# A change to a kernel

A Trainium2 kernel in Tile. Each change is traced through the code before it is run; then its result is given, and at the end why.

## The kernel

This version passes the check below. Parts that the changes do not touch are left out, as marked.

~~~python
from contextlib import ExitStack
from itertools import islice
import concourse.bass as bass
import concourse.tile as tile
from concourse import mybir
from concourse.masks import make_identity
from concourse._compat import with_exitstack
F32 = mybir.dt.float32
F16 = mybir.dt.float16
FP8 = mybir.dt.float8e4
I32 = mybir.dt.int32
AF = mybir.ActivationFunctionType
OP = mybir.AluOpType
AX = mybir.AxisListType
LN_EPS = 1e-5
L1_SLOPE = 0.01
L3_ALPHA = 0.2
L3_NEG = -1.0e12
C_OFF = 320
C_DIAG = 480
S_SCALE = 256.0
SUM_MAX = 1.0e30
LN_MAX = 11.5
LANES = ("m", "a", "c")
N_SCRATCH = {"m": 5, "a": 4, "c": 5}
N_ROW = {"m": 2, "a": 2, "c": 1}
N_HID = 6
MORE_OFF = 4
MORE_DIAG = 0
MAIN_US = 243.0
FIRST_US = 118.0
# ... lines 32 to 34 left out
def tile_four_gnn_layers(
    ctx: ExitStack,
    tc: tile.TileContext,
    x: bass.AP,
    adj: bass.AP,
    w0: bass.AP,
    b0: bass.AP,
    w1: bass.AP,
    b1: bass.AP,
    we1: bass.AP,
    be1: bass.AP,
    we2: bass.AP,
    be2: bass.AP,
    wu1: bass.AP,
    bu1: bass.AP,
    wu2: bass.AP,
    bu2: bass.AP,
    gamma: bass.AP,
    beta: bass.AP,
    w3: bass.AP,
    a3: bass.AP,
    out: bass.AP,
):
    nc = tc.nc
    B, N, D = x.shape
    P = 128
    T = N // P
    HALF = 512
    NH = N // HALF
    L = we1.shape[0]
    KB = wu1.shape[2] // P
    G = 32
    J = P // G
    Q = T // NH
    CK_OFF = (C_OFF + P - 1) // P
    CK_DIAG = (C_DIAG + P - 1) // P
    TAIL = C_OFF % P
    assert 2 * TAIL == P
    assert D == P and N % HALF == 0
# ... lines 74 to 144 stand in the diff
            for v in (we1_sb[:, l], be1_sb[:, l : l + 1]):
                nc.vector.tensor_scalar(v, v, unit[:, i, l : l + 1], None, op0=OP.mult)
    def flat(t):
        return t.rearrange("p t d -> p (t d)")
    def over_t(v, n=T):
# ... lines 150 to 161 stand in the diff
            tag, bufs = self.banks[self.turn_of % len(self.banks)]
            self.turn_of += 1
            return self.psum.tile([P, HALF], F32, tag=tag, name=name, bufs=bufs)
        def halves(self, name):
            for h in range(NH):
                ps = self.one(f"{name}_{h}").rearrange("p (t d) -> p t d", d=P)
                yield range(h * Q, (h + 1) * Q), ps
        def spread(self, src, name):
            n = src.shape[1]
            bn = self.small([P, T, 6], "bn", f"bn_{name}")[:, :n]
            for t in range(n):
                nc.vector.bn_stats(bn[:, t], src[:, t])
            st = self.small([P, 4, T], "stat", f"st_{name}")[:, :, :n]
            nc.vector.tensor_add(st[:, 0], bn[:, :, 1], bn[:, :, 4])
            nc.vector.tensor_sub(st[:, 1], bn[:, :, 1], bn[:, :, 4])
            nc.vector.tensor_add(st[:, 2], bn[:, :, 2], bn[:, :, 5])
            nc.vector.scalar_tensor_tensor(
                st[:, 1], st[:, 1], D / 4.0, st[:, 1], op0=OP.mult, op1=OP.mult
            )
            nc.vector.tensor_add(st[:, 1], st[:, 1], st[:, 2])
            nc.vector.tensor_scalar(st[:, 1], st[:, 1], 1.0 / D, LN_EPS, op0=OP.mult, op1=OP.add)
# ... lines 183 to 185 left out
        def normal(self, src, dst, func, name):
            rstd, mean, less = self.spread(src, name)
            nc.vector.scalar_tensor_tensor(less, mean, -1.0, rstd, op0=OP.mult, op1=OP.mult)
            for t in range(T):
                nc.scalar.activation(
                    dst[:, t], src[:, t], func, scale=rstd[:, t : t + 1], bias=less[:, t : t + 1]
                )
        def transposed(self, src, name, dst=None):
            dst = self.scratch(f"hT_{name}") if dst is None else dst
            for ts, ps in self.halves(f"tp_{name}"):
                for i, t in enumerate(ts):
                    nc.tensor.transpose(ps[:, i], src[:, t], ident)
# ... lines 198 to 203 left out
        def by_node(self, hT, w, name):
            for ts, ps in self.halves(f"bn_{name}"):
                for i, t in enumerate(ts):
                    nc.tensor.matmul(ps[:, i], hT[:, t], w, start=True, stop=True)
                yield slice(ts[0], ts[-1] + 1), ps
# ... lines 209 to 213 left out
        def neighbours(self, mat, z, name):
            ps = self.one(f"nb_{name}")[:, :D]
# ... lines 216 to 218 left out
        def both(self, hT, w, name):
            for t in range(0, hT.shape[1], 2):
                ps = self.one(f"bb_{name}_{t}").rearrange("p (t v d) -> p t v d", v=2, d=D)
# ... lines 222 to 226 left out
                yield slice(t, t + 2), ps
        def layer0_own(self, xt, name):
            hT = self.pre_ln(xt, f"0_{name}")
            z = self.scratch(f"z0_{name}")
            own = self.scratch(f"own_{name}")
            for sl, ps in self.both(hT, wT[:, 0:2], f"0_{name}"):
                nc.scalar.activation(z[:, sl], ps[:, :, 1], AF.Copy)
                nc.vector.tensor_add(own[:, sl], ps[:, :, 0], over_t(b0_bc, 2))
            return z, own
        def layer0_tile(self, t, mat, z, own, rdeg, name):
            ps = self.neighbours(mat, z, f"0_{name}_{t}")
            nc.vector.scalar_tensor_tensor(
                own[:, t], ps, rdeg[:, t : t + 1], own[:, t], op0=OP.mult, op1=OP.add
            )
        def layer0_end(self, xt, own):
            nc.vector.scalar_tensor_tensor(xt, own, 0.0, xt, op0=OP.max, op1=OP.add)
        def layer1(self, xt, strip, rdeg, name):
            hT = self.pre_ln(xt, f"1_{name}")
            yield 6
            z = self.scratch(f"z1_{name}")
            for sl, ps in self.by_node(hT, wT[:, 2], f"z1_{name}"):
                nc.scalar.activation(z[:, sl], ps, AF.Copy)
            o = self.scratch(f"o1_{name}")
            for t in range(T):
                ps = self.neighbours(strip(t), z, f"1_{name}_{t}")
                nc.vector.scalar_tensor_tensor(
                    o[:, t], ps, rdeg[:, t : t + 1], b1_bc, op0=OP.mult, op1=OP.add
                )
                yield 2
            nc.vector.scalar_tensor_tensor(o, o, L1_SLOPE, o, op0=OP.mult, op1=OP.max)
            nc.vector.tensor_add(xt, xt, o)
        def update(self, l, xf, xfT, msgT, dst, name):
            h2 = flat(self.scratch(f"h2s_{name}")).rearrange("p (k n) -> p k n", k=KB)
            for kb in range(KB):
                ps = self.one(f"h2_{name}_{kb}")
                for i, src in enumerate((xfT, msgT)):
                    nc.tensor.matmul(
                        ps, wu1_sb[:, l, i, kb * P : (kb + 1) * P], src,
# ... lines 265 to 267 left out
                yield 2
# ... lines 269 to 275 left out
            yield 2
            ps = self.one(f"tx_{name}").rearrange("p (t d) -> p t d", d=P)
            for t in range(Q):
                nc.tensor.transpose(ps[:, t], new[:, t], ident)
            nc.vector.tensor_add(dst, ps, xf)
            yield 1
            rstd, mean, _ = self.spread(dst, f"y_{name}")
            for t in range(Q):
                nc.vector.tensor_scalar(
                    dst[:, t], dst[:, t], mean[:, t : t + 1], rstd[:, t : t + 1],
                    op0=OP.subtract, op1=OP.mult,
                )
            yield 2
            nc.vector.tensor_mul(dst, dst, over_t(rows["gamma"][:, l], Q))
            nc.vector.tensor_add(dst, dst, over_t(rows["beta"][:, l], Q))
            yield 1
        def weights(self, e, at, total, name):
# ... lines 293 to 295 left out
            nmax = self.small([P, 1], "nmax", f"nmax_{name}")
            nc.vector.tensor_reduce(nmax, e, axis=AX.X, op=OP.max, negate=True)
            nc.scalar.activation(e, e, AF.Exp, bias=nmax, accum_out=total)
        def sums_seen(self, rsum, name):
            pass
        def layer3(self, xt, row, name):
            hT = self.pre_ln(xt, f"3_{name}")
            yield 6
            wh = self.scratch(f"wh_{name}")
            for sl, ps in self.by_node(hT, w3_sb, f"wh_{name}"):
                nc.scalar.activation(wh[:, sl], ps, AF.Copy)
            whT = self.scratch(f"whT_{name}")
            self.by_feature(hT, w3_sb, whT, f"whT_{name}")
            ps = self.one(f"wh1_ps_{name}")
            for t in range(T):
                nc.tensor.matmul(ps[:, t : t + 1], whT[:, t], a3_sb[:, 0:1], start=True, stop=True)
            wh1 = self.small([P, T], "wh1", f"wh1_{name}")
            nc.vector.tensor_copy(wh1, ps[:, :T])
            wh2 = self.scratch(f"wh2_{name}")
            self.by_feature(whT, a2_bc, wh2, f"wh2_{name}")
            wh2 = flat(wh2)
            yield 8
            o = self.scratch(f"o3_{name}")
            rsum = self.small([P, 2, T], "rsum", f"rsum_{name}")
            for t in range(T):
                at = row(t)
                own = at[:, t * P : (t + 1) * P]
                nc.vector.tensor_add(own, own, ident)
# ... lines 324 to 327 left out
                self.weights(e, at, rsum[:, 0, t : t + 1], f"{name}_{t}")
                attT = self.scratch(f"attT_{name}_{t}")
                for ks, ps in self.halves(f"attT_ps_{name}_{t}"):
                    for i, k in enumerate(ks):
                        nc.tensor.transpose(ps[:, i], e[:, k * P : (k + 1) * P], ident)
# ... lines 333 to 336 left out
                yield 5
# ... lines 338 to 340 left out
            nc.scalar.activation(neg, neg, AF.Exp)
            nc.vector.scalar_tensor_tensor(o, o, 0.0, neg, op0=OP.max, op1=OP.add)
            nc.vector.scalar_tensor_tensor(xt, o, -1.0, xt, op0=OP.add, op1=OP.add)
    OFF = [(t, s) for t in range(T) for s in range(t + 1, T)]
    BUCKETS = OFF + [(s, s) for s in range(T)]
    INDEX = {ts: i for i, ts in enumerate(BUCKETS)}
    RUNS = (
        ((3, 0, 3), (1, 0, 1)), ((2, 0, 2), (7, 4, 6)),
        ((4, 0, 4),), ((5, 0, 4),), ((6, 0, 4),), ((7, 0, 4),),
        ((6, 4, 6), (7, 6, 7), (5, 4, 5)),
    )
    GROUPS = [tuple((t, s) for s, lo, hi in g for t in range(lo, hi)) for g in RUNS]
    DIAG = [tuple((s, s) for s in range(h * Q, (h + 1) * Q)) for h in range(NH)]
    GROUPS = [DIAG[0], *GROUPS, DIAG[1]]
    SECOND = min(k for k, g in enumerate(GROUPS) if any(max(tu) >= Q for tu in g))
    FIRST = max(k for k, g in enumerate(GROUPS) if any(min(tu) < Q for tu in g))
    assert sorted(sum(GROUPS, ())) == sorted(BUCKETS)
# ... lines 358 to 364 stand in the diff
            nc.vector.scalar_tensor_tensor(e, e, L3_ALPHA, e, op0=OP.mult, op1=OP.max)
            nc.scalar.activation(e, e, AF.Exp)
            nc.vector.scalar_tensor_tensor(
                e, at, 0.0, e, op0=OP.is_gt, op1=OP.mult, accum_out=total
            )
        def sums_seen(self, rsum, name):
            seen = self.small([P, T], "seen", f"seen_{name}")
            nc.vector.tensor_tensor(seen, rsum[:, 0], rsum[:, 1], op=OP.max)
            nc.vector.tensor_scalar(seen, seen, SUM_MAX, None, op0=OP.is_le)
            one = self.small([P, 1], "seen1", f"seen1_{name}")
            nc.vector.tensor_reduce(one, seen, axis=AX.X, op=OP.min)
            nc.vector.tensor_tensor(self.fine, self.fine, one, op=OP.min)
    class Edges:
        def __init__(self, stack):
            self.work = stack.enter_context(tc.tile_pool(name="work", bufs=2))
            self.con = stack.enter_context(tc.tile_pool(name="con", bufs=1))
            self.hot = stack.enter_context(tc.tile_pool(name="hot", bufs=1))
            self.dram = stack.enter_context(
                tc.tile_pool(name="dram", bufs=2, space=bass.MemoryType.DRAM)
            )
            self.psum = stack.enter_context(
                tc.tile_pool(name="psum", bufs=1, space=bass.MemoryType.PSUM)
            )
            own = {"m": ("pre", 2), "a": ("a", 1), "c": ("c", 1)}
            self.m, self.a, self.c = (
                Lane(self.work, v, N_SCRATCH[v], self.psum, [own[v]]) for v in LANES
            )
# ... lines 392 to 398 stand in the diff
        def acc(self, h, name):
            ps = self.psum.tile([P, HALF], F32, tag=f"acc{h}", name=name)
            nc.tensor.matmul(ps, self.zero16, self.iota2, start=True, stop=True)
            return ps
        def constants(self):
            con = self.con
            self.eye16 = con.tile([P, P], F16, name="eye16")
            nc.vector.tensor_copy(self.eye16, ident)
            self.zero16 = con.tile([P, P], F16, name="zero16")
            nc.vector.memset(self.zero16, 0.0)
            self.ones16 = con.tile([P, 1], F16, name="ones16")
            nc.vector.memset(self.ones16, 1.0)
            self.iota2 = con.tile([P, HALF], F16, name="iota2")
            self.tri2 = con.tile([P, P], F16, name="tri2")
            self.low2 = con.tile([P, P], F16, name="low2")
            odd = con.tile([P, CK_DIAG], F32, name="odd")
            i0 = self.a.scratch("i0").bitcast(I32)[:, :Q]
            nc.gpsimd.iota(i0, pattern=[[2, HALF]], base=0, channel_multiplier=0)
            nc.vector.tensor_copy(self.iota2, i0)
            i1 = self.a.scratch("i1").bitcast(I32)[:, 0]
            nc.gpsimd.iota(i1, pattern=[[1, P]], base=0, channel_multiplier=-1)
            nc.vector.tensor_scalar(self.low2, i1, 0.0, 2.0, op0=OP.is_gt, op1=OP.mult)
            nc.vector.tensor_add(self.tri2, self.low2, ident)
            i2 = self.a.scratch("i2").bitcast(I32)[:, 0, :CK_DIAG]
            nc.gpsimd.iota(i2, pattern=[[2 * P, CK_DIAG]], base=1, channel_multiplier=2)
            nc.vector.tensor_copy(odd, i2)
            iota_off = con.tile([P, CK_OFF * P], F16, name="iota_off")
            nc.vector.tensor_copy(iota_off[:, :C_OFF], self.iota2[:, :C_OFF])
            nc.vector.tensor_copy(iota_off[:, C_OFF:], self.iota2[:, C_OFF - TAIL : C_OFF])
            odd_off = con.tile([P, CK_OFF], F32, name="odd_off")
            nc.vector.tensor_copy(odd_off, odd[:, :CK_OFF])
            last = odd_off[TAIL:, CK_OFF - 1 : CK_OFF]
# ... lines 431 to 436 stand in the diff
            self.be2 = con.tile([P, L], F32, name="be2_s")
# ... lines 438 to 455 stand in the diff
            for l in range(1, L):
                nc.vector.scalar_tensor_tensor(
                    lim[:, l : l + 1], top[:, l - 1, 0:1], LN_MAX, top[:, l - 1, 1:2],
                    op0=OP.mult, op1=OP.add,
                )
            mag = self.a.scratch("mag")[:, : 2 * L].rearrange("p (l h) d -> p l h d", h=2)
            nc.scalar.activation(mag, we1_sb, AF.Abs)
            ps = self.a.one("bound")
            for l in range(L):
                for h in range(2):
                    nc.tensor.matmul(
                        ps[:, 2 * l + h : 2 * l + h + 1], mag[:, l, h], lim[:, l : l + 1],
                        start=True, stop=True,
                    )
            bnd = work.tile([P, L], F32, tag="end", name="bnd")
            nc.vector.tensor_reduce(
                bnd, ps[:, : 2 * L].rearrange("p (l h) -> p l h", h=2), axis=AX.X, op=OP.add
            )
            nc.scalar.activation(lim, be1_sb, AF.Abs)
            nc.vector.tensor_add(bnd, bnd, lim)
            ps = self.a.one("bound_t")
            nc.tensor.transpose(ps[:L, :P], bnd, ident)
# ... lines 478 to 486 left out
            for i in range(2):
                nc.vector.tensor_scalar(
                    sel[:, i], ident[:L, :L], exp[:, 1 + i : 2 + i], None, op0=OP.mult
                )
            ones = work.tile([L, P], F32, tag="rank", name="ones")
            nc.vector.memset(ones, 1.0)
            ps = self.a.one("unit")
            nc.tensor.matmul(
                ps[:, : 2 * L], ones, sel.rearrange("k i l -> k (i l)"), start=True, stop=True
            )
            nc.vector.tensor_copy(unit.rearrange("p i l -> p (i l)"), ps[:, : 2 * L])
            scale_layer(0)
            self.be1 = self.con.tile([P, L, D], F32, name="be1_rows")
            for l in range(L):
                turn = self.a.scratch(f"turn_{l}")[:, 0]
                nc.vector.tensor_copy(turn, be1_sb[:, l : l + 1].to_broadcast([P, P]))
                ps = self.a.one(f"be1_{l}")
                nc.tensor.transpose(ps[:, :P], turn, ident)
                nc.vector.tensor_copy(self.be1[:, l], ps[:, :P])
        def load(self, lane, src, name):
            r = self.row(lane, name)
# ... lines 508 to 514 stand in the diff
            copy = self.dram.tile([P, T, P], F32, tag=tag, name=name)
            nc.sync.dma_start(copy, t)
            return copy
        def back(self, t, copy):
            nc.sync.dma_start(t, copy)
            return t
        def first(self, b):
            s = self.next = Batch()
            lane, name = self.a, f"{b}"
            xt = self.work.tile([P, T, D], F32, tag="x", name=f"x_{b}")
            nc.sync.dma_start(xt, x[b].rearrange("(t p) d -> p t d", p=P))
            z, own = lane.layer0_own(xt, name)
            yield 8
            s.adjT = self.dram.tile([N, N], F32, tag="adjT", name=f"adjT_{b}")
            has = self.work.tile([P, len(BUCKETS), P], FP8, tag="has", name=f"has_{b}", bufs=1)
            deg = self.work.tile([P, 2, T], F32, tag="deg", name=f"deg_{b}")
            rdeg = deg[:, 1]
            for t in range(T):
# ... lines 533 to 536 left out
                ct = self.load("a", self.columns(adj[b], t), f"ct_{b}_{t}")
                turned = lane.scratch(f"tn_{b}_{t}")
                nc.scalar.activation(turned, at, AF.Copy, accum_out=deg[:, 0, t : t + 1])
                nc.vector.reciprocal(rdeg[:, t : t + 1], deg[:, 0, t : t + 1])
                for ks, ps in lane.halves(f"tn_{b}_{t}"):
                    for i, k in enumerate(ks):
                        nc.tensor.transpose(ps[:, i], at[:, k], ident)
                    nc.scalar.activation(turned[:, ks[0] : ks[-1] + 1], ps, AF.Copy)
                nc.sync.dma_start(self.columns(s.adjT, t), turned)
                parts = [(INDEX[t, t], t, t + 1)]
                if t + 1 < T:
                    parts.append((INDEX[t, t + 1], t + 1, T))
# ... lines 549 to 553 left out
                yield 2
                lane.layer0_tile(t, ct, z, own, rdeg, name)
                yield 2
            lane.layer0_end(xt, own)
            self.count(s, has, name)
            yield 2
            yield from lane.layer1(
                xt, lambda t: self.load("a", self.columns(s.adjT, t), f"l1_{b}_{t}"), rdeg, name
            )
            s.xf = self.work.tile([P, T, D], F32, tag="xf0", name=f"xf0_{b}", bufs=1)
            s.xT = self.kept(lane.pre_ln(xt, f"2_{name}", dst=s.xf), "xT", f"xT0_{b}")
            s.x = self.kept(xt, "x", f"xk_{b}")
            yield 6
            yield from self.build(s, has, name)
        def count(self, s, has, name):
# ... lines 569 to 576 left out
            s.mid = self.work.tile([P, nb], F32, tag="mid", name=f"mid_{name}")
# ... lines 578 to 580 left out
            nc.vector.scalar_tensor_tensor(
                s.mid, po[:, :nb], -1.0, s.wid, op0=OP.mult, op1=OP.subtract
            )
            nc.vector.tensor_sub(end, s.cnt, s.mid)
            top = self.work.tile([P, 2], F32, tag="top", name=f"top_{name}")
            nc.vector.tensor_reduce(top[:, 0:1], end[:, :no], axis=AX.X, op=OP.max)
            nc.vector.tensor_reduce(top[:, 1:2], end[:, no:], axis=AX.X, op=OP.max)
            nc.vector.tensor_tensor(self.most, self.most, top, op=OP.max)
        def hot_tile(self, what, t, u, n, name):
            kind, bufs = ("d", T + MORE_DIAG) if t == u else ("o", len(OFF) + MORE_OFF)
            return self.hot.tile(
                [P, n], FP8, tag=f"{what}{kind}", name=f"{what}_{name}", bufs=bufs
            )
        def rows_hot(self, s, t, u, name):
            ck, i = slots(t, u)[1], INDEX[t, u]
            far = self.work.tile([P, HALF], F16, tag="far", name=f"far_{name}")
            nc.scalar.activation(
                far[:, : ck * P], self.iota[t == u][:, : ck * P], AF.Abs, bias=s.mid[:, i : i + 1]
            )
            on = self.hot_tile("on", t, u, ck * P, name)
            nc.vector.tensor_scalar(
                on, far[:, : ck * P], s.wid[:, i : i + 1], None, op0=OP.is_le, saturate=False
            )
            return on
        def turned(self, hot, ck, name):
            ps = self.a.one(name)
            for k in range(ck):
                nc.tensor.matmul(
                    ps[:, k * P : (k + 1) * P], hot[:, k * P : (k + 1) * P], self.eye16,
                    start=True, stop=True,
                )
# ... lines 612 to 617 stand in the diff
                for i, tu in enumerate(grp):
                    b = INDEX[tu]
                    nc.tensor.matmul(
                        pr[:, i], self.low2, s.cnt[:, b : b + 1].to_broadcast([P, P]),
                        start=True, stop=False,
                    )
                    nc.tensor.matmul(pr[:, i], has[:, b], self.tri2, start=False, stop=True)
                rank = self.work.tile([P, Q, P], F16, tag="rank", name=f"rank_{name}_{g}")
                nc.scalar.activation(rank, pr, AF.Copy)
                for i, (t, u) in enumerate(grp):
                    nm = f"{name}_{t}_{u}"
                    on = self.rows_hot(s, t, u, nm)
                    pn = self.turned(on, ck, f"pn_{nm}")
                    onT = self.hot_tile("onT", t, u, ck * P, nm)
                    nc.scalar.activation(onT, pn[:, : ck * P], AF.Copy, saturate=False)
                    pq = self.a.one(f"pq_{nm}").rearrange("p (k m) -> p k m", m=P)
                    for k in range(ck):
# ... lines 635 to 638 left out
                    nc.vector.tensor_tensor(
                        omT.rearrange("p (k m) -> p k m", m=P), pq[:, :ck],
                        self.odd[t == u][:, :, None].to_broadcast([P, ck, P]),
# ... lines 642 to 644 left out
                    om = self.hot_tile("om", t, u, c, nm)
                    nc.scalar.activation(om, pm[:, :c], AF.Copy, saturate=False)
                    s.on[t, u], s.om[t, u] = on, om
# ... lines 648 to 650 left out
                    yield 1.3
        def split(self, lane, l, h, xfT, name):
            self.parts[h] = parts = self.work.tile(
                [P, 2, Q, 2, D], F16, tag=f"part{h}", name=f"part_{name}_{h}", bufs=1
            )
            for sl, ps in lane.both(xfT, we1_sb[:, l], f"{name}_{h}"):
                nc.vector.tensor_add(ps[:, :, 1], ps[:, :, 1], over_t(self.be1[:, l], 2))
                nc.scalar.activation(parts[:, 0, sl], ps, AF.Copy)
                nc.vector.tensor_sub(parts[:, 1, sl], ps, parts[:, 0, sl])
                yield 1
        def round(self, s, l, name, before, after):
            msg = self.msg = [self.acc(0, f"msg_{name}_0"), None]
            self.late, parts, beside = [], [], before
            old, new = None, self.Group(self, s, l, 0, msg, name)
            def behind(i):
                if i == 0 and old:
                    old.scores()
                    parts.extend((old, part) for part in range(Q))
                elif parts:
                    g, part = parts.pop(0)
                    g.scatter(part)
                if len(self.late) > 1:
                    self.late.pop(0)()
            def flush():
# ... lines 675 to 680 stand in the diff
                    new = self.Group(self, s, l, k + 1, msg, name)
                if k == SECOND:
                    yield from beside
                    msg[1] = self.acc(1, f"msg_{name}_1")
                for i in range(Q):
                    g.gather(i)
                    if i == 0 and parts:
                        h, part = parts.pop(0)
                        h.scatter(part)
                    behind(i)
                    g.dots()
                    yield 2.8
                    if (k, i) == (FIRST + 2, 1):
                        flush()
                        beside = after()
                    yield from islice(beside, 2)
                g.ends()
                old = g
            for i in range(Q + 2):
                behind(i)
                yield 1
                yield from islice(beside, 2)
            flush()
            yield from beside
        class Group:
            def __init__(self, path, s, l, k, msg, name):
                self.path, self.s, self.l, self.xf, self.msg = path, s, l, s.xf, msg
                self.grp, self.name = GROUPS[k], f"{name}_{k}"
# ... lines 709 to 715 left out
                for i, (t, u) in enumerate(self.grp):
                    if i and self.grp[i - 1] == (t - 1, u):
                        self.runs[-1][1] = i + 1
                    else:
                        self.runs.append([i, i + 1])
            def load_adj(self):
                adjT = self.s.adjT
                self.adj = self.path.row("m", f"adj_{self.name}")
# ... lines 724 to 739 left out
            def gather(self, i):
                path, c = self.path, self.c
                t, u = self.grp[i]
                on, om = self.s.on[t, u], self.s.om[t, u]
                for d in range(self.nd):
                    pre = path.m.one(f"pre_{self.name}_{i}_{d}")
                    for v, node, hot in ((d, t, on), (1 - d, u, om)):
                        for k in range(2):
                            nc.tensor.matmul(
                                pre[:, :c], path.parts[node // Q][:, k, node % Q, v], hot[:, :c],
                                start=(hot is on and k == 0),
                                stop=(hot is om and k == 1),
                            )
                    if not self.diag:
                        hid = path.work.tile(
                            [P, 2, C_OFF], F16, tag="hid", name=f"hid_{self.name}_{i}_{d}", bufs=N_HID
# ... lines 756 to 764 left out
                    nc.vector.scalar_tensor_tensor(
                        hid[:, 1, :c], pre[:, :c], 0.0, hid[:, 0, :c], op0=OP.max, op1=OP.subtract
                    )
                    self.hid.append(hid)
            def dots(self):
                if self.sc is None:
                    self.sc = self.path.bank("sc", f"sc_{self.name}")
                while len(self.hid) - self.done >= J:
                    r = self.done // J
                    order = [(1, J - 1)] + [(0, g) for g in range(J)] + [(1, g) for g in range(J - 1)]
                    with ExitStack() as behind:
                        for n, (v, g) in enumerate(order):
                            ins = nc.tensor.matmul(
                                self.sc[g * G : (g + 1) * G, : self.c],
                                self.path.slide[:, self.l, G - 1 - r : 2 * G - 1 - r],
# ... lines 780 to 786 left out
            def ends(self):
                row, once = self.path.srow, self.c if self.diag else self.c - TAIL
                parts = [(row[:, :once], self.sc[:, :once])]
                if not self.diag:
                    parts.append((
                        row[:, once : self.ck * P].rearrange("p (i n) -> p i n", i=2),
                        self.sc[:, None, once : self.c].to_broadcast([P, 2, TAIL]),
                    ))
                for dst, src in parts:
                    nc.scalar.activation(
                        dst, src, AF.Tanh, bias=self.path.be2[:, self.l : self.l + 1],
                        scale=self.path.down[:, self.l : self.l + 1],
                    )
            def scores(self):
                path, ck, per, name = self.path, self.ck, self.per, self.name
                row = path.srow
                pt = path.bank("sc", f"pt_{name}")
                for k in range(ck):
                    nc.tensor.transpose(pt[:, k * P : (k + 1) * P], row[:, k * P : (k + 1) * P], ident)
                pt = pt[:, : ck * P].rearrange("p (c r) -> p c r", r=G)[:, :, :per]
                u = path.work.tile([P, CK_DIAG * J * 2], F32, tag="u", name=f"u_{name}")
# ... lines 808 to 810 left out
                nc.vector.scalar_tensor_tensor(
                    u2[:, :, :, 0], pt, S_SCALE, u2[:, :, :, 1], op0=OP.mult, op1=OP.subtract
# ... lines 813 to 818 left out
                for d in range(self.nd):
                    for i in range(Q):
# ... lines 821 to 827 left out
                        nc.vector.tensor_tensor(
                            pair[:, i % 2, :ck], right[:, :ck], v.to_broadcast([P, ck, P]), op=OP.mult
                        )
                        self.val[d, i] = pair[:, i % 2]
            def scatter(self, part):
                each = self.rows // Q
                for j in range(part * each, (part + 1) * each):
# ... lines 835 to 850 left out
                    if i == Q - 1:
# ... lines 852 to 858 left out
                        self.path.late.append(lambda d=d, upd=upd: self.messages(d, upd))
            def messages(self, d, upd):
# ... lines 861 to 867 left out
                if d:
                    for i, (t, u) in enumerate(self.grp):
# ... lines 870 to 878 left out
        def between(self, l, h, msg, old, oldT, xf, copy, name):
            lane = self.up[h]
            xT, msgT = self.halves_of(lane.scratch(f"xm_{name}"))
            self.back(xT, oldT)
            self.off(msg, msgT)
            yield from lane.update(l, old, xT, msgT, xf, name)
            xT = lane.scratch(f"xfT_{name}")[:, :Q]
            ps = lane.one(f"tp_{name}").rearrange("p (t d) -> p t d", d=P)
            for t in range(Q):
                nc.tensor.transpose(ps[:, t], xf[:, t], ident)
            nc.scalar.activation(xT, ps, AF.Copy)
            nc.sync.dma_start(copy, xT)
            yield 1
            yield from self.split(lane, l + 1, h, xT, name)
        def main(self, s, b):
            xT = self.back(self.m.scratch(f"xT_{b}"), s.xT)
            self.parts = [None] * NH
            for h, half in enumerate(self.halves_of(xT)):
                yield from self.split(self.m, 0, h, half, f"{b}")
            s.xf, s.xT = self.halves_of(s.xf), self.halves_of(s.xT)
            before = iter(())
            for l in range(L):
                name = f"{b}_{l}"
                if l + 1 == L:
                    yield from self.round(s, l, name, before, lambda: iter(()))
                    break
                xf = [
                    self.work.tile([P, Q, D], F32, tag=f"xf{l + 1}_{h}", name=f"xf_{name}_{h}", bufs=1)
# ... lines 907 to 915 left out
                yield from self.round(s, l, name, before, lambda: half(0))
# ... lines 917 to 920 left out
                self.off(self.msg[h], s.pairs[h][:, Q:])
        def last(self, s, b):
            def row(t):
                return flat(
                    self.load(
                        "c", adj[b, t * P : (t + 1) * P, :].rearrange("p (k n) -> p k n", n=P),
                        f"a3_{b}_{t}",
                    )
                )
            lane = self.c
            new = lane.scratch(f"y_{b}")
            for h, dst in enumerate(self.halves_of(new)):
                xT, msgT = self.halves_of(s.pairs[h])
                self.back(xT, s.xT[h])
                yield from lane.update(L - 1, s.xf[h], xT, msgT, dst, f"{b}_{L - 1}_{h}")
            xt = self.back(self.work.tile([P, T, D], F32, tag="x", name=f"xb_{b}"), s.x)
            nc.vector.tensor_add(xt, xt, new)
# ... lines 938 to 959 stand in the diff
            out_of = [[0.0, i, gen, us] for i, (gen, us) in enumerate(lanes)]
            while out_of:
                least = min(out_of, key=lambda v: v[:2])
                us = next(least[2], None)
                if us is None:
                    out_of.remove(least)
                else:
                    least[0] += us / least[3]
    class Pairs(Layers):
        def __init__(self, stack):
            work = stack.enter_context(tc.tile_pool(name="work_d", bufs=2))
            psum = stack.enter_context(
                tc.tile_pool(name="psum_d", bufs=2, space=bass.MemoryType.PSUM)
            )
            super().__init__(work, "", 12, psum, [("one", 2)])
            self.big = stack.enter_context(tc.tile_pool(name="big_d", bufs=1))
            self.n_row = 0
# ... lines 977 to 982 left out
        def edge(self, l, xf, xfT, name):
            aT = self.work.tile([P, T, P], F32, tag="aT", name=f"aT_{name}", bufs=1)
            self.by_feature(xfT, we1_sb[:, l, 0], aT, f"a_{name}")
            aT = flat(aT)
            nc.vector.tensor_scalar(aT, aT, be1_sb[:, l : l + 1], None, op0=OP.add)
            bT = self.work.tile([P, T, P], F32, tag="bT", name=f"bT_{name}", bufs=1)
            self.by_feature(xfT, we1_sb[:, l, 1], bT, f"b_{name}")
            bT = flat(bT)
            msg = self.psum.tile([P, NH, HALF], F32, tag="msg", name=f"msg_{name}", bufs=1)
            for mb in range(T):
                sc = self.psum.tile([P, NH, HALF], F32, tag="sc", name=f"sc_{name}_{mb}")
                for r in range(G):
                    hid = []
                    for j in range(J):
                        m = mb * P + j * G + r
                        h = flat(self.scratch(f"hid_{name}_{m}"))
                        self.pair_hidden(h, aT, bT[:, m : m + 1])
                        hid.append(h)
                    for h in range(NH):
                        for j in range(J):
                            nc.tensor.matmul(
                                sc[j * G : (j + 1) * G, h],
                                slide[:, l, G - 1 - r : 2 * G - 1 - r],
                                hid[j][:, h * HALF : (h + 1) * HALF],
                                start=(r == 0), stop=(r == G - 1),
                            )
                upd = self.work.tile([P, N], F32, tag="upd", name=f"upd_{name}_{mb}")
                nc.scalar.activation(
                    upd, sc.rearrange("p h n -> p (h n)"), AF.Sigmoid, bias=be2_bc[:, l : l + 1]
# ... lines 1012 to 1019 left out
        def batch(self, b):
            xb = x[bass.ds(b, 1)].rearrange("o (t p) d -> p (o t) d", p=P)
            ob = out[bass.ds(b, 1)].rearrange("o (t p) d -> p (o t) d", p=P)
            ab = adj[bass.ds(b, 1)].rearrange("o (t p) n -> p (o t) n", p=P)
            xt = self.work.tile([P, T, D], F32, tag="x", name="xd", bufs=1)
# ... lines 1025 to 1032 left out
            for k in range(T):
                for ts, ps in self.halves(f"aT_d_{k}"):
                    for i, t in enumerate(ts):
                        nc.tensor.transpose(ps[:, i], at[:, t, k * P : (k + 1) * P], ident)
# ... lines 1037 to 1039 left out
            z, own = self.layer0_own(xt, "d")
            for t in range(T):
                self.layer0_tile(t, at[:, :, t * P : (t + 1) * P], z, own, rdeg, "d")
            self.layer0_end(xt, own)
            for _ in self.layer1(xt, lambda t: adjT[:, :, t * P : (t + 1) * P], rdeg, "d"):
                pass
            xf = self.scratch("xf_d")
            xfT = self.pre_ln(xt, "2_d", dst=xf)
            for l in range(L):
# ... lines 1049 to 1053 left out
                for h in range(NH):
# ... lines 1055 to 1057 left out
                    ):
                        pass
# ... lines 1060 to 1063 left out
            for _ in self.layer3(xt, lambda t: at[:, t], "d"):
                pass
            nc.sync.dma_start(ob, xt)
    flag = const.tile([1, 1], I32, name="flag")
    with ExitStack() as stack:
# ... lines 1069 to 1071 left out
        nc.vector.tensor_scalar(over[:, 0:1], path.most[:, 0:1], 2.0 * C_OFF, None, op0=OP.is_gt)
        nc.vector.tensor_scalar(over[:, 1:2], path.most[:, 1:2], 2.0 * C_DIAG, None, op0=OP.is_gt)
        nc.vector.tensor_scalar(over[:, 2:3], path.c.fine, 0.5, None, op0=OP.is_lt)
# ... lines 1075 to 1079 left out
        nc.vector.tensor_scalar(flag, over[:1, 0:1], 0.5, None, op0=OP.is_gt)
    full = nc.values_load(
        flag[0:1, 0:1], min_val=0, max_val=1, skip_runtime_bounds_check_because="a flag of 0 or 1"
# ... lines 1083 to 1095 left out
def kernel(**inputs):
    import numpy as _np
    import concourse.bacc as _bacc
    import concourse.tile as _tile
    from concourse import mybir as _mybir
    from concourse.bass_utils import run_bass_kernel_spmd as _run
    nc = _bacc.Bacc("TRN2", target_bir_lowering=False, num_devices=1)
    arrays, args = {}, []
    for name in _INS:
        a = _np.ascontiguousarray(inputs[name])
        arrays[f"in_{name}_dram"] = a
        args.append(nc.dram_tensor(f"in_{name}_dram", a.shape, _mybir.dt.from_np(a.dtype), kind="ExternalInput").ap())
    for i, (shape, dtype) in enumerate(_OUTS):
        dt = _mybir.dt.from_np(_np.dtype(dtype))
        args.append(nc.dram_tensor(f"out_{i}_dram", shape, dt, kind="ExternalOutput").ap())
# ... lines 1111 to 1115 left out
~~~

## The check

Each version is built for the chip and then run in the instruction-level simulator with its race detector on. The run must end, and the outputs must be finite and agree with the reference within bounds. A version can fail by a data race, a semaphore race, a deadlock, NaN or inf, wrong values, a read of memory that it has not written, or a refusal by the build. The simulator fills memory that was never written with NaN and refuses most reads of bytes that still belong to an earlier tile. Tile gives a tile its slot at its first write; tiles of one tag take their slots in the order in which the code first writes them, while other ready work may be reordered; a deadlock over slots is found when the kernel is built.

## Change 1, to the kernel above

~~~diff
--- before.py
+++ after.py
@@ -74,71 +74,70 @@
     const = ctx.enter_context(tc.tile_pool(name="const", bufs=1))
     ident = const.tile([P, P], F32, name="ident")
     make_identity(nc, ident)
-    w3_sb = const.tile([P, D], F32, name="w3_sb")
-    nc.scalar.dma_start(w3_sb, w3)
-    a3_sb = const.tile([P, 2], F32, name="a3_sb")
-    nc.scalar.dma_start(a3_sb, a3.rearrange("(h d) o -> d (h o)", h=2))
+    w01_sb = const.tile([P, 3, D], F32, name="w01_sb")
+    nc.sync.dma_start(w01_sb[:, :2], w0.rearrange("o (h d) -> o h d", h=2))
+    nc.sync.dma_start(w01_sb[:, 2], w1)
+    b0_bc = const.tile([P, D], F32, name="b0_bc")
+    nc.scalar.dma_start(b0_bc, b0[None, :].broadcast_to([P, D]))
     we1_sb = const.tile([P, L, 2, D], F32, name="we1_sb")
+    we2_sb = const.tile([P, L], F32, name="we2_sb")
+    we2_rows = const.tile([P, L, D], F32, name="we2_rows")
+    be1_sb = const.tile([P, L], F32, name="be1_sb")
+    scale_sb = const.tile([P, L, 2], F32, name="scale_sb")
+    with nc.allow_non_contiguous_dma(reason="small columns of weights, once"):
+        nc.scalar.dma_start(we2_sb, we2.rearrange("l d o -> d (l o)"))
+        nc.scalar.dma_start(we2_rows, we2.rearrange("l d o -> (o l) d")[None].broadcast_to([P, L, D]))
+        nc.scalar.dma_start(be1_sb, be1.rearrange("l d -> d l"))
+        nc.scalar.dma_start(scale_sb[:, :, 0], gamma.rearrange("l d -> d l"))
+        nc.scalar.dma_start(scale_sb[:, :, 1], beta.rearrange("l d -> d l"))
+    for l in range(L):
+        nc.scalar.dma_start(we1_sb[:, l], we1[l].rearrange("(h d) e -> d h e", h=2))
+    b1_bc = const.tile([P, D], F32, name="b1_bc")
+    nc.scalar.dma_start(b1_bc, b1[None, :].broadcast_to([P, D]))
+    be2_bc = const.tile([P, L], F32, name="be2_bc")
+    nc.scalar.dma_start(be2_bc, be2.rearrange("l o -> o l").broadcast_to([P, L]))
     wu1_sb = const.tile([P, L, 2, KB * P], F32, name="wu1_sb")
     wu2_sb = const.tile([P, L, KB, D], F32, name="wu2_sb")
     for l in range(L):
-        nc.scalar.dma_start(we1_sb[:, l], we1[l].rearrange("(h d) e -> d h e", h=2))
         nc.scalar.dma_start(wu1_sb[:, l], wu1[l].rearrange("(h d) k -> d h k", h=2))
         nc.scalar.dma_start(wu2_sb[:, l], wu2[l].rearrange("(k p) d -> p k d", p=P))
-    we2_sb = const.tile([P, L], F32, name="we2_sb")
-    be1_sb = const.tile([P, L], F32, name="be1_sb")
     bu1_sb = const.tile([P, L, KB], F32, name="bu1_sb")
     bu2_sb = const.tile([P, L], F32, name="bu2_sb")
     with nc.allow_non_contiguous_dma(reason="small columns of weights, once"):
-        nc.scalar.dma_start(we2_sb, we2.rearrange("l d o -> d (l o)"))
-        nc.scalar.dma_start(be1_sb, be1.rearrange("l d -> d l"))
         nc.scalar.dma_start(bu2_sb, bu2.rearrange("l d -> d l"))
         for l in range(L):
             nc.scalar.dma_start(bu1_sb[:, l], bu1[l].rearrange("(k p) -> p k", p=P))
-    be2_bc = const.tile([P, L], F32, name="be2_bc")
-    nc.scalar.dma_start(be2_bc, be2.rearrange("l o -> o l").broadcast_to([P, L]))
-    b0_bc = const.tile([P, D], F32, name="b0_bc")
-    nc.scalar.dma_start(b0_bc, b0[None, :].broadcast_to([P, D]))
-    b1_bc = const.tile([P, D], F32, name="b1_bc")
-    nc.scalar.dma_start(b1_bc, b1[None, :].broadcast_to([P, D]))
     rows = {}
     for name, v in (("gamma", gamma), ("beta", beta)):
         rows[name] = const.tile([P, L, D], F32, name=f"{name}_bc")
         for l in range(L):
             nc.scalar.dma_start(rows[name][:, l], v[l : l + 1, :].broadcast_to([P, D]))
+    w3_sb = const.tile([P, D], F32, name="w3_sb")
+    nc.scalar.dma_start(w3_sb, w3)
+    a3_sb = const.tile([P, 2], F32, name="a3_sb")
+    nc.scalar.dma_start(a3_sb, a3.rearrange("(h d) o -> d (h o)", h=2))
     half_neg = const.tile([P, T], F32, name="half_neg")
     nc.vector.memset(half_neg, -0.5)
     a2_bc = const.tile([P, P], F32, name="a2_bc")
-    nc.vector.tensor_copy(a2_bc, a3_sb[:, 1:2].to_broadcast([P, P]))
     slide = const.tile([P, L, 2 * G - 1], F32, name="slide")
     nc.vector.memset(slide, 0.0)
-    with tc.tile_pool(name="fold", bufs=1) as fold:
-        mag = fold.tile([P, L, D], F32, name="we2_mag")
-        nc.scalar.dma_start(mag, we2.rearrange("l d o -> (o l) d")[None].broadcast_to([P, L, D]))
-        nc.scalar.activation(mag, mag, AF.Abs)
-        below = fold.tile([P, L], F32, name="below")
-        nc.vector.tensor_single_scalar(below, we2_sb, 0.0, op=OP.is_lt)
-        nc.vector.scalar_tensor_tensor(
-            slide[:, :, G - 1], we2_sb, 0.0, below, op0=OP.is_gt, op1=OP.subtract
-        )
-        nc.scalar.activation(below, we2_sb, AF.Abs)
-        nc.vector.tensor_mul(be1_sb, be1_sb, below)
+    wT = w01_sb
+    with tc.tile_pool(name="w_ps", bufs=1, space=bass.MemoryType.PSUM) as w_ps:
+        wT_ps = w_ps.tile([P, 3, P], F32, name="wT_ps")
+        for k in range(3):
+            nc.tensor.transpose(wT_ps[:, k], w01_sb[:, k], ident)
+        nc.vector.tensor_copy(wT, wT_ps)
+    def fold_weights():
+        nc.vector.tensor_copy(a2_bc, a3_sb[:, 1:2].to_broadcast([P, P]))
+        signs = slide[:, :, G - 1]
+        nc.scalar.activation(signs, we2_sb, AF.Sign)
+        nc.vector.tensor_mul(we2_sb, we2_sb, signs)
+        nc.vector.tensor_mul(be1_sb, be1_sb, we2_sb)
+        nc.scalar.activation(we2_rows, we2_rows, AF.Abs)
         for l in range(L):
             nc.vector.tensor_mul(
-                we1_sb[:, l], we1_sb[:, l], mag[:, l, None, :].to_broadcast([P, 2, D])
-            )
-    wT = const.tile([P, 3, D], F32, name="wT")
-    with tc.tile_pool(name="w_tmp", bufs=1) as w_tmp, tc.tile_pool(
-        name="w_ps", bufs=1, space=bass.MemoryType.PSUM
-    ) as w_ps:
-        w0_sb = w_tmp.tile([P, 2, D], F32, name="w0_sb")
-        nc.scalar.dma_start(w0_sb, w0.rearrange("o (h d) -> o h d", h=2))
-        w1_sb = w_tmp.tile([P, D], F32, name="w1_sb")
-        nc.scalar.dma_start(w1_sb, w1)
-        wT_ps = w_ps.tile([P, T, P], F32, name="wT_ps")
-        for k, src in enumerate((w0_sb[:, 0], w0_sb[:, 1], w1_sb)):
-            nc.tensor.transpose(wT_ps[:, k], src, ident)
-        nc.vector.tensor_copy(wT, wT_ps[:, :3])
+                we1_sb[:, l], we1_sb[:, l], we2_rows[:, l, None, :].to_broadcast([P, 2, D])
+            )
     unit = const.tile([P, 2, L], F32, name="unit")
     def scale_layer(i):
         for l in range(L):
@@ -150,12 +149,13 @@
         return v[:, None, :].to_broadcast([P, n, D])
     class Layers:
         def __init__(self, work, lane, n_scratch, psum, banks):
-            self.work, self.lane, self.n_scratch = work, lane, n_scratch
+            self.work, self.lane = work, lane
+            self.homes, self.home = [(f"h{lane}", n_scratch)], 0
             self.psum, self.banks, self.turn_of = psum, banks, 0
         def scratch(self, name):
-            return self.work.tile(
-                [P, T, P], F32, tag=f"h{self.lane}", name=name, bufs=self.n_scratch
-            )
+            tag, bufs = self.homes[self.home % len(self.homes)]
+            self.home += 1
+            return self.work.tile([P, T, P], F32, tag=tag, name=name, bufs=bufs)
         def small(self, shape, tag, name):
             return self.work.tile(shape, F32, tag=f"{tag}{self.lane}", name=name)
         def one(self, name):
@@ -358,7 +358,7 @@
     def slots(t, s):
         return (C_DIAG, CK_DIAG) if t == s else (C_OFF, CK_OFF)
     class Batch:
-        pass
+        builds = iter(())
     class Lane(Layers):
         fine = None
         def weights(self, e, at, total, name):
@@ -392,7 +392,7 @@
             self.up = [
                 Lane(self.work, "m", N_SCRATCH["m"], self.psum, [(f"acc{h}", 1)]) for h in range(NH)
             ]
-            self.alone = [own[v] for v in ("a", "m", "c", "m")]
+            self.own, self.rows_of, self.n_rows = own, {}, 0
             self.constants()
         def bank(self, tag, name):
             return self.psum.tile([P, HALF], F32, tag=tag, name=name)
@@ -431,6 +431,15 @@
             nc.vector.tensor_scalar(last, last, -2.0 * TAIL, None, op0=OP.add)
             self.iota = {True: self.iota2, False: iota_off}
             self.odd = {True: odd, False: odd_off}
+            self.c.fine = con.tile([P, 1], F32, name="fine")
+            nc.vector.memset(self.c.fine, 1.0)
+            self.srow = con.tile([P, CK_DIAG * P], F32, name="srow")
+            nc.vector.memset(self.srow, 0.0)
+            self.most = con.tile([P, 2], F32, name="most")
+            nc.vector.memset(self.most, 0.0)
+        def scaled(self):
+            con = self.con
+            fold_weights()
             self.scale_terms()
             self.slide = con.tile([P, L, 2 * G - 1], F16, name="slide16")
             nc.vector.tensor_copy(self.slide, slide)
@@ -438,18 +447,9 @@
             nc.vector.tensor_scalar(self.be2, be2_bc, 0.5, None, op0=OP.mult)
             self.down = con.tile([P, L], F32, name="down")
             nc.vector.tensor_scalar(self.down, unit[:, 1], 0.5, None, op0=OP.mult)
-            self.c.fine = con.tile([P, 1], F32, name="fine")
-            nc.vector.memset(self.c.fine, 1.0)
-            self.srow = con.tile([P, CK_DIAG * P], F32, name="srow")
-            nc.vector.memset(self.srow, 0.0)
-            self.most = con.tile([P, 2], F32, name="most")
-            nc.vector.memset(self.most, 0.0)
         def scale_terms(self):
             work = self.work
-            top = work.tile([P, L, 2], F32, tag="mid", name="top_x")
-            with nc.allow_non_contiguous_dma(reason="small columns of weights, once"):
-                nc.scalar.dma_start(top[:, :, 0], gamma.rearrange("l d -> d l"))
-                nc.scalar.dma_start(top[:, :, 1], beta.rearrange("l d -> d l"))
+            top = scale_sb
             nc.scalar.activation(top, top, AF.Abs)
             lim = work.tile([P, L], F32, tag="deg", name="lim_x")
             nc.vector.memset(lim, LN_MAX)
@@ -508,7 +508,15 @@
             nc.sync.dma_start(r, src)
             return r
         def row(self, lane, name):
-            return self.work.tile([P, T, P], F32, tag=f"row{lane}", name=name, bufs=N_ROW[lane])
+            homes = self.rows_of.get(lane, lane)
+            v = homes[self.n_rows % len(homes)]
+            self.n_rows += 1
+            return self.work.tile([P, T, P], F32, tag=f"row{v}", name=name, bufs=N_ROW[v])
+        def alone(self, lane, others):
+            v = lane.lane
+            lane.banks = [self.own[w] for w in others or v]
+            lane.homes = [(f"h{w}", N_SCRATCH[w]) for w in others or v]
+            self.rows_of[v] = others or v
         def columns(self, mat, t):
             return mat[:, t * P : (t + 1) * P].rearrange("(k p) n -> p k n", p=P)
         def kept(self, t, tag, name):
@@ -612,6 +620,7 @@
             return ps
         def build(self, s, has, name):
             s.on, s.onT, s.om, s.omT = {}, {}, {}, {}
+            yield 0
             for g, grp in enumerate(GROUPS):
                 c, ck = slots(*grp[0])
                 pr = self.a.one(f"pr_{name}_{g}").rearrange("p (k m) -> p k m", m=P)
@@ -675,6 +684,8 @@
                 while self.late:
                     self.late.pop(0)()
             for k in range(len(GROUPS)):
+                while any(tu not in s.om for g in GROUPS[: k + 2] for tu in g):
+                    yield next(s.builds)
                 g = new
                 g.load_adj()
                 if k + 1 < len(GROUPS):
@@ -938,22 +949,30 @@
             yield from lane.layer3(xt, row, f"{b}")
             nc.sync.dma_start(out[b].rearrange("(t p) d -> p t d", p=P), xt)
         def run(self):
-            own = self.a.banks, self.c.banks
-            self.a.banks = self.alone
-            for _ in self.first(0):
-                pass
-            self.a.banks = own[0]
+            self.alone(self.a, "amcam")
+            first = self.first(0)
+            next(first)
+            self.scaled()
+            for us in first:
+                if us == 0:
+                    break
+            self.alone(self.a, "")
+            self.a.banks = [self.own["c"], self.own["a"]]
+            self.next.builds = first
             done = None
             for b in range(B):
                 s = self.next
                 lanes = [(self.main(s, b), MAIN_US)]
                 if b:
+                    self.a.banks = [self.own["a"]]
                     lanes.append((self.last(done, b - 1), LAST_US))
                 if b + 1 < B:
                     lanes.append((self.first(b + 1), FIRST_US))
+                else:
+                    self.c.banks = [self.own["c"], self.own["a"]]
                 self.weave(lanes)
                 done = s
-            self.c.banks = self.alone
+            self.alone(self.c, "cmamc")
             for _ in self.last(done, B - 1):
                 pass
         def weave(self, lanes):
~~~

### Trace

1. The hunks in order.
- Constants: loads are reordered. `w01_sb` comes on the sync queue and `wT = w01_sb`. `we2_rows` and `scale_sb` are new const tiles. `wT_ps` shrinks to `[P, 3, P]`. The folding moves into `fold_weights()`, which uses `AF.Sign`.
- `Layers`: `scratch` rotates over `homes`, as `one` does over `banks`.
- `Batch`: gains the class attribute `builds = iter(())`.
- `Edges.__init__`: keeps `own`, `rows_of`, `n_rows`.
- `constants`: the `fine`, `srow`, `most` memsets move up. `scaled()` is split off.
- `scale_terms`: `top` is `scale_sb`.
- `row` and `alone`: row tags rotate.
- `build`: a `yield 0` after the four dicts.
- `round`: before group k it drives `s.builds` until groups up to k+1 are in `s.om`.
- `run`: breaks out of `first(0)` at the 0, stores the rest in `self.next.builds`, and changes banks.

2. Constants. The three transposes read `w01_sb`, then `nc.vector.tensor_copy(wT, wT_ps)` writes over it. Is that a hazard? The copy reads `wT_ps`, which needs all three transposes, so the reads are over. `wT_ps` is 3·128·4 = 1536 bytes, inside a 2 KiB bank. VectorE reads one PSUM input there, which is legal. Closed.

3. Fold values. `signs` is +1, 0 or -1, as the removed is_gt minus is_lt gave. `we2_sb` becomes |we2|, and be1 and we1 are multiplied by |we2| as before. `slide` is memset at the top and column G-1 is written in `fold_weights()`. `scaled()` calls that before `scale_terms()` and before `self.slide` is copied, so `scale_layer(0)` still acts on folded weights. `a2_bc` is written there too, before `layer3`. `scale_sb` is loaded in both columns before its Abs. Closed.

4. Does anything in `first(0)` before `scaled()` need the moved terms? The first `next` runs `layer0_own`, which reads `wT`, `b0_bc` and `ident`. `self.a.one` and `self.a.scratch` exist. No name is missing.

5. `alone(self.a, "amcam")`: tags ha(4), hm(5), hc(5), and rows a(2), m(2), c(1). `constants` took three scratch tiles (i0, i1, i2). Long-lived during layer 0 are z and own, two slots out of fourteen. The banks a, pre, c are read out promptly in printed code. With `""`, `others or v` gives "a". Nothing blocks here.

6. The `yield 0`. In `first(0)` the earlier yields are 8, 2, 6, so the break falls exactly in `build`, with `s.on` to `s.omT` created. In `weave`, 0 is not None and adds 0. `next(s.builds)` stops being called once every pair is in `s.om`, and the last pair is followed by `yield 1.3`, so no StopIteration occurs. For b ≥ 1 the weave has exhausted `first`, so the empty iterator is not asked. Whether `Group.__init__` for group 0 reads `s.on` lies in lines left out.

7. What does the delayed build hold? `build(s, has, name)` reads `has[:, b]` for every group: `nc.tensor.matmul(pr[:, i], has[:, b], self.tri2, ...)`. The tile is `tag="has", ..., bufs=1`. Before the change all these reads stood ahead of `main(s, 0)`. Now they are traced from inside `main(s, 0)`, beside `first(1)`, which makes `has_1` under the same single-slot tag. (With B = 1 there would be no `first(1)`; `run` and its lanes are written for several batches.)

8. Where does `first(1)` write `has_1` relative to those reads? Run the weave with 243 for main and 118 for first.
- `first(1)` yields 8: 0.068.
- main: two `split` calls of 2 yields each = 4. Then at k=0 groups 0 and 1, 8 pairs at 1.3 = 10.4, total 14.4 (0.059). One gather yield brings 17.2 (0.071).
- `first(1)` resumes with t=0: rows, transposes, `parts`. The writing lines 549-553 are left out, but `parts` indexes `has`, and `self.count(s, has, name)` follows the loop. Seven groups of build(0) have not been traced.

9. Middle and end. Each k costs 4·2.8 = 11.2, plus 5.2 for the next group's four pairs. The last group, 8, is asked for at k=7, at about 14.4 + 7·11.2 + 6·5.2 = 124 before its own pairs, a fraction of 0.51. In `first(1)` that is about 60. Its loop ends at 8 + 8·4 = 40, `count` follows at once, and layer 1 begins at 42. So `count` of batch 1 and the loop before it stand in the code ahead of the last groups of build(0), by a margin of about 20 units on its own scale. Unprinted extra yields would have to be large to reverse this.

10. Does that order cause a wait that cannot end? `has_1` gets its slot only after `has_0` is released, which needs every reader in build(0), group 8 included. Group 8 needs `pr = self.a.one(...)`, and its `turned` and `pq` tiles, on lane a's banks. For b=0 these are `[self.own["c"], self.own["a"]]`, one buffer each, shared by `first(1)` because its `lane` is `self.a`.

11. Could build(0) simply be scheduled ahead while `has_1` waits? Its matmuls do not depend on `has_1`, and ready work may be reordered. But tiles of one tag are first written in code order, so group 8's `pr` on tag a or c cannot be written before the earlier tiles of `first(1)` on that tag.
   - `count(1)` takes `po`, which is read at `s.mid` and derives from `has_1`; its allocation is in lines left out, so the argument should not rest on that tile alone.
   - After `count`, `layer1` and its `by_node` and `neighbours` tiles use `lane.one` in any case.

12. A second chain on the row slots. Lane a then has `rowa` with 2 buffers. The strip read to form `has_1` (from `at` or `turned`, not printed) cannot be released while that write waits. If it is `at`, at_0 and at_1 hold both row slots, and `ct` of t=1 has none. If it is `turned`, the four `ha` slots, which also hold z and own of batch 1, fill after two trips. Either way the next `neighbours` or transpose, on tags a and c, has an input that never comes or a read-out into a scratch tile that never gets its slot, and build(0)'s later `pr` queues behind it.

13. Closing the loop: the `has_1` write waits for the `has_0` release, which waits for build(0) groups 2 to 8. Those wait for banks a or c, behind tiles of `first(1)` that wait for row or scratch slots held by the `has_1` write. The cycle is fixed by code order, not by timing on the chip. No printed line gives `has` a second slot or holds `first(1)` back until the build is finished.

14. Remaining places. `self.alone(self.c, "cmamc")` runs after main ends, so its extra tags are free. For b ≥ 1, `first` finishes in its weave, so the overlap exists only at b=0. `srow` and `most` are memset before use.

15. Weighing. Values, operands and names hold. The delayed `build` against the single-slot `has` tag is the one fault found. It would be met while the kernel is built, ahead of any race or value check. The residual doubt is the unprinted lines and the batch count. The forecast is a deadlock over slots.

Verdict before the run: it deadlocks (chance of passing: 10 in 100).

### Result

The version deadlocked.

~~~text
DeadlockException: Deadlock detected!
Tile a3_0_1_8061 (needed by I-8062, InstDMACopy from kernel.py::508) is waiting for a slot of tag 'rowc' of pool 'work' (bufs=1); all of that tag's slots are held by a3_0_0_7864.
Tile xb_0_7053 (needed by I-7054, InstDMACopy from kernel.py::527) is waiting for a slot of tag 'x' of pool 'work' (bufs=2); all of that tag's slots are held by x_1_809, x_2_6004.
Tile has_1_1123 (needed by I-1145, InstTensorTensor from kernel.py::558) is waiting for a slot of tag 'has' of pool 'work' (bufs=1); all of that tag's slots are held by has_0_293.
Tile at_1_2_1355 (needed by I-1356, InstDMACopy from kernel.py::508) is waiting for a slot of tag 'rowa' of pool 'work' (bufs=2); all of that tag's slots are held by ct_1_0_1127, ct_1_1_1189.
Tile pre_0_0_3_1_0_2006 (needed by I-2007, InstMatmult from kernel.py::759) is waiting for a slot of tag 'pre' of pool 'psum' (bufs=2); all of that tag's slots are held by pre_0_0_3_0_0_1933, pre_0_0_3_0_1_1941.
Tile adj_0_0_5_2600 (needed by I-2601, InstDMACopy from kernel.py::738) is waiting for a slot of tag 'rowm' of pool 'work' (bufs=2); all of that tag's slots are held by adj_0_0_3_1930, adj_0_0_4_2250.
If the tiles on a line above must be live at the same time, raise bufs= for their tag or give some of them another tag.
  line 1130, in kernel: with _tile.TileContext(nc) as tc:
~~~

## Trying a fix

Steps 7 to 13 found it: has_1_1123 waits for the one 'has' slot, held by has_0_293, and the full 'rowa' and 'pre' tags follow. A repair must trace build(0) to its end before `has_1`; draining it in `first` needs no second slot.

~~~diff
--- before.py
+++ after.py
@@ -394,4 +394,5 @@
             ]
             self.own, self.rows_of, self.n_rows = own, {}, 0
+            self.next = Batch()
             self.constants()
         def bank(self, tag, name):
@@ -528,4 +529,5 @@
             return t
         def first(self, b):
+            builds = self.next.builds
             s = self.next = Batch()
             lane, name = self.a, f"{b}"
@@ -535,4 +537,5 @@
             yield 8
             s.adjT = self.dram.tile([N, N], F32, tag="adjT", name=f"adjT_{b}")
+            yield from builds
             has = self.work.tile([P, len(BUCKETS), P], FP8, tag="has", name=f"has_{b}", bufs=1)
             deg = self.work.tile([P, 2, T], F32, tag="deg", name=f"deg_{b}")
~~~

Every read of `has_0` now stands in the code before the first write of `has_1`, and the `on` and `om` slots cover all 36 pairs. Main and `first(1)` share one generator, never entered twice at once; once it is exhausted, every pair is in `s.om`. No tile is added. The risk is a second fault behind this one: another tag, the SBUF total or the rotated homes at the end. That leaves a moderate doubt. Chance of passing: 77 in 100.

The patched version passed the check.

The run confirms that draining `builds` before `has_1` ends the deadlock; the patched version was not run on a chip. It cures the fault for the check and keeps the deferral, but in code order batch 1's whole layer-0 loop now comes after all of `build(0)`. "A repair must trace build(0) to its end" is too strong: the last `has[:, b]` read is enough, or a second slot, whose space no run tested. No other printed place shows the slip.

## Why change 1 failed

The deciding rule is the check's: tiles of one tag are first written in code order, and with `bufs=1` the next tile waits until every use of the earlier one is over. Before the change, `for _ in self.first(0): pass` wrote all nine groups' reads of `has` before `main(s, 0)` and `first(1)` began. The return link through the PSUM tags "c" and "a" is only likely, since the message names neither.

On a chip. The build stops while the instructions are being ordered, so no program exists and nothing reaches a chip.

The trace in hindsight. The forecast was right, and steps 7 and 8 decided it. Recounted, 14.4, 17.2, 124 and 0.51 hold.

Step 12 took the wrong strip for its first case. "at_0 and at_1 hold both row slots, and `ct` of t=1 has none" did not come about: `ct_1_0_1127` and `ct_1_1_1189` hold them, and `at_1_2_1355` has none. Its alternative of filled `ha` slots is not in the message. Both were guesses at left-out lines.

Step 13's "groups 2 to 8" is one group too many: group 3's first two tiles already hold both `pre` slots, so group 2's gathers were over and its `om` tiles built. Step 7's doubt about the batch count is settled by `x_2_6004`: at least three batches.

The patched version's pass fits steps 7 and 8: it changes no slot count, only the place of the rest of `build(0)` in the code. The bank tiles of `build(0)` move together with its reads of `has_0`, so the pass does not settle which tag closed the cycle.

To carry over. When a generator's tail is deferred into interleaved work, find every tile that tail still uses and count the slots of its tag. Where the tile that must take over a slot is first written ahead of the last such use in code order, check that nothing this use needs waits in turn on that write, through the slots of another tag for instance. Placing the write after the last use is the simple way out.
